# A change to a kernel

A Trainium2 kernel in raw Bass. Each change is traced through the code before it is run; then its result is given, and at the end why.

## The inputs

From the reference program:

~~~python
kernel_name = 'mk_xattn_ffn_d4_seqx_r8_c213b9'
~~~

The reference program's inputs, by name, type and shape:

~~~text
x: float32 [32, 64, 128]
ctx_1024: float32 [32, 64, 128]
_lenS2: int32 [32]
mask_BxS2_bk0: bool [32, 64]
L0_xattn_igate_w: float32 [4, 384]
L0_xattn_igate_b: float32 [4]
L0_xattn_fgate_w: float32 [4, 384]
L0_xattn_fgate_b: float32 [4]
L0_xattn_out_w: float32 [128]
L0_ffn_router_w: float32 [8, 128]
L0_ffn_w1: float32 [8, 256, 128]
L0_ffn_b1: float32 [8, 256]
L0_ffn_w2: float32 [8, 128, 256]
L0_ffn_b2: float32 [8, 128]
L1_xattn_Wq: float32 [128, 1024]
L1_xattn_Wk: float32 [128, 1024]
L1_xattn_Wv: float32 [128, 1024]
L1_xattn_Wo: float32 [1024, 128]
L1_xattn_q_norm_w: float32 [64]
L1_xattn_k_norm_w: float32 [64]
L1_ffn_gate_w: float32 [8, 128]
L1_ffn_up_w: float32 [8, 128, 128]
L1_ffn_up_b: float32 [8, 128]
L1_ffn_down_w: float32 [8, 128, 128]
L1_ffn_down_b: float32 [8, 128]
L1_ffn_sh_up_w: float32 [128, 128]
L1_ffn_sh_up_b: float32 [128]
L1_ffn_sh_down_w: float32 [128, 128]
L1_ffn_sh_down_b: float32 [128]
L2_xattn_sa_wq: float32 [128, 1024]
L2_xattn_sa_wk: float32 [128, 1024]
L2_xattn_sa_wv: float32 [128, 1024]
L2_xattn_sa_wo: float32 [1024, 128]
L2_xattn_sa_bo: float32 [128]
L2_xattn_ca_wq: float32 [128, 1024]
L2_xattn_ca_wk: float32 [128, 1024]
L2_xattn_ca_wv: float32 [128, 1024]
L2_xattn_ca_wo: float32 [1024, 128]
L2_xattn_ca_bo: float32 [128]
L2_xattn_ln1_g: float32 [128]
L2_xattn_ln1_b: float32 [128]
L2_xattn_ln2_g: float32 [128]
L2_xattn_ln2_b: float32 [128]
L2_xattn_ln3_g: float32 [128]
L2_xattn_ln3_b: float32 [128]
L2_xattn_fc1_w: float32 [128, 512]
L2_xattn_fc1_b: float32 [512]
L2_xattn_fc2_w: float32 [512, 128]
L2_xattn_fc2_b: float32 [128]
L2_ffn_ternary_weight: int32 [128, 128]
L2_ffn_bias: float32 [128]
L2_ffn_act_scale: float32 []
L3_xattn_Wq: float32 [128, 128]
L3_xattn_bq: float32 [128]
L3_xattn_Wk: float32 [128, 128]
L3_xattn_bk: float32 [128]
L3_xattn_Wv: float32 [128, 128]
L3_xattn_bv: float32 [128]
L3_xattn_Wo: float32 [128, 128]
L3_xattn_bo: float32 [128]
L3_ffn_W_in: float32 [128, 512]
L3_ffn_b_in: float32 [512]
L3_ffn_W_out: float32 [512, 128]
L3_ffn_b_out: float32 [128]
~~~

## The kernel

This version passes the check below. Parts that the changes do not touch are left out, as marked.

~~~python
from contextlib import ExitStack
import concourse.bass as bass
from concourse import mybir
F32 = mybir.dt.float32
I32 = mybir.dt.int32
U32 = mybir.dt.uint32
U8 = mybir.dt.uint8
ALU = mybir.AluOpType
ACT = mybir.ActivationFunctionType
AX = mybir.AxisListType.X
ABSMAX = bass.bass_isa.ReduceOp.absmax
P = 128
B, S, D = 32, 64, 128
T = B * S
TILES = T // P
PAIRS = TILES // 2
PT = 2 * P
# ... lines 18 to 35 left out
class Stage:
    def __init__(self, index, units, before, sems, reps=PAIRS, ring=6):
# ... lines 38 to 42 left out
        self.per = {e: sum(1 for _, k in units if k == e) for e in "av"}
        self.ring = ring
    def bank(self, name):
        return self.names.index(name) % self.ring
    def filled(self, p, name):
        return p * len(self.units) + (self.filled0 + self.names.index(name) + 1)
# ... lines 49 to 54 left out
    def emptied_before(self, p, name):
        return self._emptied(p, self.names.index(name), 1)
# ... lines 57 to 62 left out
def build_program(nc, wpack, x_in, ctx_in, ctxT_in, rows_in, moeb_in, lens_in, mask_in, tern_in, scale_in, out,
                  layers=8):
    es = ExitStack()
    with es:
        def sb(name, shape, dt=F32):
            return es.enter_context(nc.sbuf_tensor(name, shape, dt))
# ... lines 69 to 71 left out
        wcol, at = {}, 0
        for name, n in SECTIONS:
            wcol[name] = (at, n)
            at += n
        def w(name):
            a, n = wcol[name]
            return W[:, a:a + n]
        x_all = sb("x_all", [P, TILES, D])
        xT_all = sb("xT_all", [P, T])
        ctxT_all = sb("ctxT_all", [P, T])
        tok_all = sb("tok_all", [P, TILES, D])
        neg_len = sb("neg_len", [P, T])
        neg_mask = sb("neg_mask", [P, T])
        rows = sb("rows", [P, len(ROWS), D])
        moeb = sb("moeb", [9, 2, D])
        ternw = sb("ternw", [P, D])
# ... lines 88 to 90 left out
        xn = sb("xn", [P, 2, D])
        xr = sb("xr", [P, 2, D])
# ... lines 93 to 98 left out
        work = sb("work", [P, 12288])
        small = sb("small", [P, 512])
        iota8 = sb("iota8", [P, 16])
        ix = sb("ix", [P, 2, 8], U32)
        row1 = sb("row1", [P, 1])
        row2 = sb("row2", [P, 1])
        row1h = sb("row1h", [P, 4])
        negrow2 = sb("negrow2", [P, 4])
# ... lines 107 to 112 stand in the diff
        iseq = sb("iseq", [P, S])
        lensf = sb("lensf", [P, B])
        actscale = sb("actscale", [P, 2])
        amax = sb("amax", [P, 16])
        warm = sb("warm", [P, 2])
        big = es.enter_context(nc.psum_tensor("banks", [P, 8, 512], F32))
        def bank(i):
            return big[:, i, :]
# ... lines 121 to 124 left out
        tern_i = work[:, 10304:10304 + D].bitcast(I32)
        def row(name, n=2):
            i = ROWS.index(name)
            return rows[:, i:i + 1, :].to_broadcast([P, n, D])
# ... lines 129 to 138 left out
        banks_filled = sem("banks_filled")
        act_emptied = sem("act_emptied")
        dve_emptied = sem("dve_emptied")
# ... lines 142 to 152 left out
        sems = {"a": act_emptied, "v": dve_emptied}
        stages = []
        def stage(units, reps=PAIRS):
            s = Stage(len(stages), units, stages[-1] if stages else None, sems, reps)
            stages.append(s)
            return s
        def pipelined(these, mixing, inputs, late, tail=[]):
            s = stage([])
            s.pro = stage(inputs + late, 1)
            s.body = stage(these + inputs + mixing + late + tail, PAIRS - 1)
            s.epi = stage(these + mixing + tail, 1)
            return s
        first = stage([("none", "a")])
        first.units = []
        first.per = {"a": 0, "v": 0}
        lstm = stage([])
        lstm_units = [("gates", "a"), ("argD", "v"), ("maxD", "a"), ("qk", "v"), ("num", "a")]
        lstm.pro = stage([("gates", "a")], 1)
        lstm.body = stage(lstm_units, PAIRS - 1)
        lstm.epi = stage([u for u in lstm_units if u[0] != "gates"], 1)
# ... lines 173 to 186 left out
        moe0 = stage(moe_units(8, 4, 2))
        scores4 = [(f"s{u}{half}", "v") for u in range(2) for half in range(2)]
        mixing8 = [(f"{k}{u}{n}", "a") for k in "po" for u in range(2) for n in range(2)]
        values4 = [(f"v{c}", "a") for c in range(4)]
        att1 = pipelined(scores4, mixing8, [(f"tok{u}{c}", "a") for u in range(2) for c in range(4)],
                         values4 + [(f"turn{u}{c}", "av"[c % 2]) for u in range(2) for c in range(4)])
        moe1 = stage(moe_units(5, 5, 2))
        satt = pipelined(scores4, mixing8, [(f"qk{c}", "a") for c in range(8)], values4)
# ... lines 195 to 207 stand in the diff
                8: [hid3, out3]}
        run = [s for k in range(layers + 1) for s in plan[k]]
        weight_group = {lstm: 0, moe0: 1, att1: 2, moe1: 3}
        class Handoff:
            def __init__(self, name, n):
                self.sem, self.n = sem(name), n
            def at(self, p, k):
                return self.sem, p * self.n + k
        main = (st[:], mv[:], var[:], rstd[:])
        inner = (small[:, 0:12].rearrange("p (u n) -> p u n", u=2), small[:, 12:16].rearrange("p (u n) -> p u n", u=2),
                 small[:, 16:18], small[:, 18:20])
# ... lines 219 to 250 left out
        def turn_normed(pe, g):
            pe.wait_ge(xn_ready, g)
            pe.wait_ge(xt_stored, g)
            for u in range(2):
                ins = pe.transpose(xtbank[:, u * P:(u + 1) * P], xn[:, u, :], ident[:])
            ins.then_inc(xt_filled, 1)
        settled = sem("settled")
        def settle(pe):
            pe.sem_inc(settled, 1)
        def store_turned(act, g, p):
            act.wait_ge(xt_filled, g + BUMP)
            act.activation(cols(xT_all, p), xtbank, ACT.Copy).then_inc(xt_stored, 1)
        def g_of(s, p):
            return p + PAIRS * stages_run.index(s)
# ... lines 265 to 267 left out
        def before(eng, p):
            return eng.snap((p + (PAIRS - 1)) & (PAIRS - 1))
# ... lines 270 to 319 left out
        def steps_lstm(eng, part):
            s = lstm
            for ring, this, nxt in ((s.pro, False, True), (s.body, True, True), (s.epi, True, False)):
                if eng is nc.tensor:
                    eng.wait_ge(act_emptied, ring.base["a"])
                    eng.wait_ge(dve_emptied, ring.base["v"])
# ... lines 326 to 331 left out
        def lstm_tensor(pe):
            s = lstm
            gw = w("gates").rearrange("p (k n) -> p k n", k=6)
            def part(ring, i, p, this, nxt, last=True):
                if nxt:
                    pe.wait_ge(xt_stored, g_of(s, p) + 3 - PAIRS)
                    settle(pe)
                    pe.wait_ge(*ring.bank_free(i, "gates"))
                    bk = bank(ring.bank("gates"))
# ... lines 341 to 347 left out
                if this:
                    pe.wait_ge(*h_lstm["operands"].at(p, 1))
                    pe.wait_ge(*h_lstm["rows"].at(p, 1))
# ... lines 351 to 363 left out
                    pe.wait_ge(staged, g_of(s, p) + 1 - PAIRS)
                    settle(pe)
                    pe.wait_ge(*ring.bank_free(i, "qk"))
# ... lines 367 to 373 left out
                if this:
                    pe.wait_ge(*ring.emptied(i, "qk"))
# ... lines 376 to 378 left out
                    bk = bank(ring.bank("num"))
# ... lines 380 to 392 left out
        def lstm_scalar(act):
            s = lstm
            def part(ring, i, p, this, nxt, last=True):
                if nxt:
                    act.wait_ge(banks_filled, ring.filled(i, "gates"))
                    bk = bank(ring.bank("gates"))
                    act.activation(lstm_ig, bk[:, 0:PT], ACT.Identity, bias=w("gate_bias")[:, 0:1])
                    act.activation(lstm_z, bk[:, PT:2 * PT], ACT.Identity,
                                   bias=w("gate_bias")[:, 1:2]).then_inc(act_emptied, 1)
                if this and last:
                    store_turned(act, g_of(s, p - 1), before(act, p - 1 if isinstance(p, int) else p + (PAIRS - 1)))
                if this:
                    act.wait_ge(*ring.emptied(i, "argD"))
                    act.wait_ge(banks_filled, ring.filled(i, "maxD"))
                    m8 = bank(ring.bank("maxD"))[:, 0:PT].rearrange("p (u h r) -> p u h r", u=2, h=4)
                    act.activation(lstm_em.rearrange("p (u h) -> p u h", u=2), m8[:, :, :, 0], ACT.Exp,
                                   scale=-1.0).then_inc(act_emptied, 1)
                    act.activation(lstm_D, lstm_D, ACT.Exp).then_inc(h_lstm["D"].sem, 1)
                if nxt:
                    act.wait_ge(*h_lstm["abs"].at(p + 1, 1))
                    act.activation(lstm_e, lstm_e, ACT.Exp, scale=-1.0)
                    act.drain()
                    act.activation(lstm_e, lstm_e, ACT.Ln, bias=1.0).then_inc(h_lstm["ln"].sem, 1)
                if this:
                    act.wait_ge(banks_filled, ring.filled(i, "num"))
                    act.activation(lstm_h, bank(ring.bank("num"))[:, 0:264].rearrange("p (g e) -> p g e", e=33),
                                   ACT.Copy).then_inc(act_emptied, 1)
                if nxt:
                    act.activation(lstm_v[:, :, :, 0:32], pair(tok_all, p + 1).rearrange("p u (h e) -> p u h e", h=4),
                                   ACT.Copy)
                    act.wait_ge(*h_lstm["scans"].at(p + 1, 1))
                    act.activation(lstm_L, lstm_g, ACT.Identity, scale=row1[:], bias=row2[:])
                    for h in range(2):
                        ins = act.activation(lstm_R[:, h, :], lstm_G, ACT.Identity, scale=negrow2[:, h:h + 1],
                                             bias=row1h[:, h:h + 1])
                    ins.then_inc(h_lstm["operands"].sem, 1)
# ... lines 429 to 433 left out
        def lstm_vector(v):
# ... lines 435 to 439 left out
            def scans(p):
                v.wait_ge(*h_lstm["ln"].at(p, 1))
# ... lines 442 to 455 left out
            def exponent(ring, i):
                v.wait_ge(banks_filled, ring.filled(i, "argD"))
                v.tensor_tensor(lstm_D.rearrange("p (g k) -> p g k", g=8),
                                bank(ring.bank("argD")).rearrange("p (g k) -> p g k", g=8),
                                causal[:, None, :].to_broadcast([P, 8, S]), ALU.add).then_inc(dve_emptied, 1)
            def decayed(ring, i, p):
                v.wait_ge(*h_lstm["D"].at(p, 1))
                v.wait_ge(banks_filled, ring.filled(i, "qk"))
                v.scalar_tensor_tensor(out=lstm_C, in0=bank(ring.bank("qk")), scalar=32.0 ** -0.5, in1=lstm_D,
                                       op0=ALU.mult, op1=ALU.mult).then_inc(dve_emptied, 1)
            def divided(ring, i, p):
                v.wait_ge(*ring.emptied(i, "num"))
                v.scalar_tensor_tensor(out=lstm_hv, in0=lstm_h[:, :, 32], scalar=-1.0, in1=lstm_h[:, :, 32],
                                       op0=ALU.mult, op1=ALU.max)
                v.drain()
                v.tensor_tensor(lstm_hv, lstm_hv, lstm_em, ALU.max)
                v.drain()
                v.tensor_scalar(lstm_hv, lstm_hv, 1e-8, None, ALU.add)
                v.drain()
                v.reciprocal(lstm_hr, lstm_hv)
                v.drain()
                v.tensor_tensor(lstm_n, lstm_h[:, :, 0:32], lstm_hr[:, :, None].to_broadcast([P, 8, 32]), ALU.mult)
                v.drain()
                v.reduce_sum(lstm_hm, lstm_n, AX)
                v.drain()
                v.tensor_scalar(lstm_hm, lstm_hm, 1.0 / 32, None, ALU.mult)
                v.drain()
                v.tensor_tensor(lstm_n, lstm_n, lstm_hm[:, :, None].to_broadcast([P, 8, 32]), ALU.subtract)
                v.drain()
                v.tensor_tensor(lstm_n2, lstm_n, lstm_n, ALU.mult)
                v.drain()
                v.reduce_sum(lstm_hs, lstm_n2, AX)
                v.drain()
                v.tensor_scalar(lstm_hs, lstm_hs, 1.0 / 32, 1e-5, ALU.mult, ALU.add).then_inc(h_lstm["hvar"].sem, 1)
            def scaled(p):
                v.wait_ge(*h_lstm["hroot"].at(p, 1))
# ... lines 492 to 499 left out
            def ending(p):
                v.wait_ge(xt_filled, g_of(s, p) + BUMP)
# ... lines 502 to 533 left out
        def moe(tag, s, pre, experts, chunks, func, layer):
# ... lines 535 to 544 left out
            def tensor(pe):
                pe.wait_ge(weights_in[weight_group[s]], 16)
                with pe.Fori(0, PAIRS) as p:
                    g = g_of(s, p)
                    pe.wait_ge(staged, g + 1 - PAIRS)
                    for n, name in enumerate(s.names):
                        if name == "combT":
                            pe.wait_ge(*comb_ready.at(p, 1))
                        pe.wait_ge(*s.bank_free(p, name))
                        bk = bank(s.bank(name))
# ... lines 555 to 588 left out
            def scalar(act):
                with act.Fori(0, PAIRS) as p:
                    for name in ups:
                        j = int(name[2:])
                        act.wait_ge(banks_filled, s.filled(p, name))
                        for c in range(2 * j, min(2 * j + 2, nch)):
                            ins = act.activation(hT[:, c, :], bank(s.bank(name))[:, (c % 2) * PT:(c % 2 + 1) * PT],
                                                 func, bias=w(pre + "_upb")[:, c:c + 1])
                        ins.then_inc(act_emptied, 1)
                    store_turned(act, g_of(s, p), before(act, p))
            def vector(v):
                def sort(p):
                    v.wait_ge(banks_filled, s.filled(p, "route"))
                    v.tensor_copy(lg, bank(s.bank("route"))[:, 0:16].rearrange("p (u e) -> p u e", u=2)) \
                        .then_inc(dve_emptied, 1)
# ... lines 604 to 613 left out
                def weigh(p):
                    v.wait_ge(*given.at(p, 1))
# ... lines 616 to 641 left out
                def combine(p):
                    v.drain()
                    for name in s.names[1:]:
                        if name.startswith("up"):
                            continue
                        v.wait_ge(banks_filled, s.filled(p, name))
                        if name == "combT":
                            v.tensor_copy(combT[0:experts, :], bank(s.bank(name))[0:experts, 0:PT]) \
                                .then_inc(dve_emptied, 1)
# ... lines 651 to 653 left out
                        bk = bank(s.bank(name)).rearrange("p (u e d) -> p u e d", u=2, e=2)
# ... lines 655 to 657 left out
                        ins.then_inc(dve_emptied, 1)
# ... lines 659 to 670 left out
                def ending(p):
                    v.wait_ge(xt_filled, g_of(s, p) + BUMP)
# ... lines 673 to 693 left out
            def pool(g, p):
                g.wait_ge(*asked.at(p, 1))
# ... lines 696 to 704 left out
        pT = work[:, 8192:10240].rearrange("p (u c t) -> p u c t", u=2, c=8)
        oT = work[:, 10240:12288].rearrange("p (u c t) -> p u c t", u=2, c=8)
        mxs = small[:, 0:32].rearrange("p (u g) -> p u g", u=2)
        rs = small[:, 32:64].rearrange("p (u g) -> p u g", u=2)
        ssq = small[:, 64:128]
        rsq = small[:, 128:192]
        def soft_in(v, s, i, p, u, neg, h):
            every = sm[:, u, :].rearrange("p (g k) -> p g k", k=S)
            if neg is not None:
                for half in range(2):
                    v.wait_ge(banks_filled, s.filled(i, f"s{u}{half}"))
                    v.tensor_tensor(sm[:, u, 512 * half:512 * half + 512].rearrange("p (c k) -> p c k", k=P),
                                    bank(s.bank(f"s{u}{half}")).rearrange("p (c k) -> p c k", k=P),
                                    cols(neg, p)[:, None, u * P:(u + 1) * P].to_broadcast([P, 4, P]), ALU.add) \
                        .then_inc(dve_emptied, 1)
                v.drain()
                v.reduce_max(mxs[:, u, :], every, AX)
                v.drain()
                v.tensor_tensor(every, every, mxs[:, u, :, None].to_broadcast([P, 16, S]), ALU.subtract) \
                    .then_inc(h["arg"].sem, 1)
                return
            for half in range(2):
                v.wait_ge(banks_filled, s.filled(i, f"s{u}{half}"))
                v.reduce_max(mxs[:, u, 8 * half:8 * half + 8],
                             bank(s.bank(f"s{u}{half}")).rearrange("p (g k) -> p g k", k=S), AX)
            v.drain()
            for half in range(2):
                v.tensor_tensor(every[:, 8 * half:8 * half + 8, :],
                                bank(s.bank(f"s{u}{half}")).rearrange("p (g k) -> p g k", k=S),
                                mxs[:, u, 8 * half:8 * half + 8, None].to_broadcast([P, 8, S]), ALU.subtract) \
                    .then_inc(dve_emptied, 1)
            v.drain().then_inc(h["arg"].sem, 1)
        def soft_exp(act, p, u, scale, h):
            act.wait_ge(*h["arg"].at(p, u + 1))
            act.activation(sm[:, u, :], sm[:, u, :], ACT.Exp, scale=scale).then_inc(h["exp"].sem, 1)
        def soft_out(v, p, u, h):
            every = sm[:, u, :].rearrange("p (g k) -> p g k", k=S)
            v.wait_ge(*h["exp"].at(p, u + 1))
            v.reduce_sum(rs[:, u, :], every, AX)
            v.drain()
            v.reciprocal(rs[:, u, :], rs[:, u, :])
# ... lines 746 to 753 stand in the diff
                for c in range(4):
                    ins = pe.transpose(bank(s.bank(name))[:, c * P:(c + 1) * P],
                                       sm[:, u, 512 * half + c * P:512 * half + (c + 1) * P], ident[:])
                ins.then_inc(banks_filled, 1)
        def store_probs(act, s, i, u):
            for half in range(2):
                act.wait_ge(banks_filled, s.filled(i, f"p{u}{half}"))
                act.activation(pT[:, u, 4 * half:4 * half + 4, :].rearrange("p c t -> p (c t)"),
                               bank(s.bank(f"p{u}{half}")), ACT.Copy).then_inc(act_emptied, 1)
        def steps(eng, s, part):
            for ring, this, nxt in ((s.pro, False, True), (s.body, True, True), (s.epi, True, False)):
                if eng is nc.tensor:
                    eng.wait_ge(act_emptied, ring.base["a"])
                    eng.wait_ge(dve_emptied, ring.base["v"])
                if ring is s.body:
# ... lines 769 to 773 left out
        def attention(tag, s, wq, wk, wv, wo, normed, group, neg, end):
            h = {k: Handoff(f"{tag}_{k}", 2) for k in ("arg", "exp", "prob")}
            if normed:
                h["var"] = Handoff(f"{tag}_variances", 1)
                h["root"] = Handoff(f"{tag}_roots", 1)
                h["scaled"] = Handoff(f"{tag}_scaled", 2)
            wq, wk, wv = (w(n).rearrange("p (c f) -> p c f", f=P) for n in (wq, wk, wv))
            wo = w(wo).rearrange("p (c f) -> p c f", f=D)
# ... lines 782 to 788 left out
            def scores(pe, s, i, u):
                for half in range(2):
                    name = f"s{u}{half}"
                    pe.wait_ge(*s.bank_free(i, name))
                    settle(pe)
                    bk = bank(s.bank(name))
                    for c in range(4):
                        hp = 4 * half + c
                        for b in range(2):
                            for par in range(2):
                                r0, t0 = par * S, (2 * u + b) * S
# ... lines 800 to 803 left out
            def project(pe, s, i):
# ... lines 805 to 813 left out
                for c in range(8):
                    wt, src = (wq, xs) if c < 4 else (wk, vsrc)
                    pe.wait_ge(*s.bank_free(i, f"qk{c}"))
# ... lines 817 to 828 left out
            def turn_qk(pe, s, i, p):
                for u in range(2):
                    pe.wait_ge(*h["scaled"].at(p, u + 1))
                    for c in range(4):
                        pe.wait_ge(*s.bank_free(i, f"turn{u}{c}"))
                        for j in range(4):
                            a = (4 * (c % 2) + j) * P
                            ins = pe.transpose(bank(s.bank(f"turn{u}{c}"))[:, j * P:(j + 1) * P],
                                               tok(u, c // 2)[:, a:a + P], ident[:])
                        ins.then_inc(banks_filled, 1)
            def mix(pe, s, i, u):
                pe.wait_ge(*s.emptied(i, f"p{u}1"))
                settle(pe)
                for b in range(2):
                    name = f"o{u}{b}"
                    pe.wait_ge(*s.bank_free(i, name))
                    settle(pe)
                    bk = bank(s.bank(name))
                    for hp in range(8):
                        for par in range(2):
                            ins = pe.matmul(bk[par * S:(par + 1) * S, hp * S:(hp + 1) * S],
                                            vv[b * S:(b + 1) * S, u, (2 * hp + par) * S:(2 * hp + par + 1) * S],
                                            pT[b * S:(b + 1) * S, u, hp, par * S:(par + 1) * S],
                                            start=True, stop=True)
                    ins.then_inc(banks_filled, 1)
            def tensor(pe):
                def result(ring, i):
                    for u in range(2):
                        if i is not None:
                            pe.wait_ge(*ring.emptied(i, f"o{u}1"))
                        for c in range(8):
                            ins = pe.matmul(ybank[:, u, :], oT[:, u, c, :], wo[:, c, :], start=(c == 0),
                                            stop=(c == 7))
                    ins.then_inc(y_filled, 1)
                def part(ring, i, p, this, nxt, last=True):
                    if this:
                        if ring is s.body:
                            pe.wait_ge(*ring.emptied_before(i, "turn12" if normed else "qk7"))
                            if normed:
                                pe.wait_ge(*ring.emptied_before(i, "turn13"))
                        settle(pe)
                        scores(pe, ring, i, 0)
                        scores(pe, ring, i, 1)
                    if nxt:
                        pe.wait_ge(staged, g_of(s, p) + 2 - PAIRS)
                        project(pe, ring, i)
# ... lines 875 to 885 stand in the diff
                        values(pe, ring, i)
                    if nxt and normed:
                        turn_qk(pe, ring, i, p + 1)
                    if this:
                        turn_normed(pe, g_of(s, p))
                    if not nxt:
# ... lines 892 to 894 left out
            def scalar(act):
                def part(ring, i, p, this, nxt, last=True):
                    def projected(name):
# ... lines 898 to 900 left out
                        act.wait_ge(banks_filled, ring.filled(i, name))
                        if normed:
                            u, k, half = int(name[3]), c // 2, 512 * (c % 2)
                            act.activation(tok(u, k)[:, half:half + 512], bank(ring.bank(name)), ACT.Copy)
                            act.activation(squares(u, k)[:, half:half + 512], bank(ring.bank(name)), ACT.Square) \
                                .then_inc(act_emptied, 1)
                        else:
                            dst = (qT if c < 4 else kT)[:, 2 * (c % 4):2 * (c % 4) + 2, :]
                            act.activation(dst.rearrange("p c t -> p (c t)"), bank(ring.bank(name)), ACT.Copy) \
                                .then_inc(act_emptied, 1)
                    names = [n for n in s.pro.names if n.startswith("tok" if normed else "qk")]
                    for name in names[0:1]:
                        projected(name)
                    if this:
                        soft_exp(act, p, 0, scale, h)
                    for name in names[1:4]:
                        projected(name)
                    if this:
                        soft_exp(act, p, 1, scale, h)
                    for name in names[4:]:
                        projected(name)
                    if this:
                        store_probs(act, ring, i, 0)
                        store_probs(act, ring, i, 1)
                    if nxt:
                        if normed:
                            act.wait_ge(*h["var"].at(p + 1, 1))
# ... lines 928 to 930 left out
                    if this:
                        for u in range(2):
                            for b in range(2):
                                act.wait_ge(banks_filled, ring.filled(i, f"o{u}{b}"))
                                act.activation(oT[:, u, :, b * S:(b + 1) * S],
                                               bank(ring.bank(f"o{u}{b}")).rearrange("p (c q) -> p c q", q=S),
                                               ACT.Copy).then_inc(act_emptied, 1)
                    if nxt:
                        if ring is s.pro and tag == "sa":
                            act.wait_ge(xn_ready, g_of(s, 0))
                        for c in range(4):
                            act.wait_ge(banks_filled, ring.filled(i, f"v{c}"))
                            act.activation(vv[:, c // 2, 512 * (c % 2):512 * (c % 2) + 512], bank(ring.bank(f"v{c}")),
                                           ACT.Copy).then_inc(act_emptied, 1)
                    if nxt and normed:
                        for u in range(2):
                            for c in (0, 2):
                                name = f"turn{u}{c}"
                                act.wait_ge(banks_filled, ring.filled(i, name))
                                dst = (qT if c < 2 else kT)[:, 0:4, u * P:(u + 1) * P]
                                act.activation(dst, bank(ring.bank(name)).rearrange("p (c t) -> p c t", t=P),
                                               ACT.Copy, scale=w("a1_norm")[:, c // 2:c // 2 + 1]) \
                                    .then_inc(act_emptied, 1)
# ... lines 954 to 956 left out
            def vector(v):
# ... lines 958 to 965 left out
                def divide(p):
                    v.wait_ge(*h["root"].at(p, 1))
# ... lines 968 to 973 left out
                def turned(ring, i):
                    for u in range(2):
                        for c in (1, 3):
                            name = f"turn{u}{c}"
                            v.wait_ge(banks_filled, ring.filled(i, name))
                            dst = (qT if c < 2 else kT)[:, 4:8, u * P:(u + 1) * P]
                            v.tensor_scalar(dst, bank(ring.bank(name)).rearrange("p (c t) -> p c t", t=P),
                                            w("a1_norm")[:, c // 2:c // 2 + 1], None, ALU.mult) \
                                .then_inc(dve_emptied, 1)
# ... lines 983 to 1013 left out
        def end_residual(bias=None):
# ... lines 1015 to 1020 left out
            def second_part(v, s, p):
                v.wait_ge(xt_filled, g_of(s, p) + BUMP)
                norm_apply(v, xr, xn, root(s, p, 1)).then_inc(xn_ready, 1)
            return first_part, second_part
        def end_decoder(gain, shift, bias):
# ... lines 1026 to 1030 left out
            def second_part(v, s, p):
                v.wait_ge(xt_filled, g_of(s, p) + BUMP)
# ... lines 1033 to 1038 left out
                v.tensor_tensor(pair(tok_all, p), xn[:], row(bias), ALU.add).then_inc(xn_ready, 1)
# ... lines 1040 to 1042 left out
        def ffn_tensor(pe):
            s = ffn2
            pe.wait_ge(xn_ready, g_of(s, 0))
            def up(p):
                pe.wait_ge(staged, g_of(s, p) + 1 - PAIRS)
                up_product(pe, s, p, w("fc1"), xs)
                pe.drain().then_inc(inputs_used, 1)
            def down(p):
                pe.wait_ge(*s.emptied(p, "up1"))
                pe.wait_ge(*y_read.at(p, 1))
# ... lines 1053 to 1076 left out
        def ffn_scalar(act):
            s = ffn2
            def hidden(p):
                for j in range(2):
                    act.wait_ge(banks_filled, s.filled(p, f"up{j}"))
# ... lines 1082 to 1084 left out
                    ins.then_inc(act_emptied, 1)
# ... lines 1086 to 1090 left out
        def ffn_vector(v):
            s = ffn2
            def outer(p):
                v.wait_ge(xt_filled, g_of(s, p) + BUMP)
# ... lines 1095 to 1127 left out
        def tern_tensor(pe):
            s = tern
            pe.wait_ge(converted, 1)
            for p in range(PAIRS):
                pe.wait_ge(*tern_ready.at(p, 1))
# ... lines 1133 to 1140 left out
        def tern_vector(v):
# ... lines 1142 to 1145 left out
            v.reciprocal(actscale[:, 1:2], actscale[:, 0:1])
            def quantised(half):
                v.wait_ge(xt_stored, g_of(s, PAIRS // 2 * (half + 1)) + 1 - PAIRS)
# ... lines 1149 to 1165 left out
            def step(p, half=None):
# ... lines 1167 to 1174 left out
                v.wait_ge(xt_filled, g_of(s, p) + BUMP)
                norm_apply(v, xr, xn, root(s, p, 1)).then_inc(xn_ready, 1)
            v.wait_ge(tern_filled, 1)
            v.drain().then_inc(inputs_used, PAIRS)
            quantised(0)
            v.drain().then_inc(tern_ready.sem, 1)
            step(0, half=1)
            with v.Fori(1, PAIRS) as p:
# ... lines 1183 to 1193 stand in the diff
        def steps3(eng, part):
            s = att3
            for ring in (s.pro, s.one, s.body, s.epi):
                if eng is nc.tensor:
                    eng.wait_ge(act_emptied, ring.base["a"])
                    eng.wait_ge(dve_emptied, ring.base["v"])
                if ring is s.pro:
                    part(ring, 0, -1, None)
                elif ring is s.one:
                    part(ring, 0, 0, 1)
                elif ring is s.body:
# ... lines 1205 to 1209 left out
        def att3_tensor(pe):
            s = att3
            def heads(ring, i, p, name):
                pe.wait_ge(*h3["values"].at(p, 1))
                settle(pe)
                pe.wait_ge(*ring.bank_free(i, name))
                settle(pe)
# ... lines 1217 to 1225 stand in the diff
                pe.wait_ge(*ring.emptied(i, source))
                settle(pe)
                pe.wait_ge(*ring.bank_free(i, name))
                for u in range(2):
                    ins = pe.transpose(bank(ring.bank(name))[:, u * P:(u + 1) * P], o3[:, u, :], ident[:])
                ins.then_inc(banks_filled, 1)
# ... lines 1232 to 1234 left out
                    ins = pe.matmul(ybank[:, u, :], o3T[:, u * P:(u + 1) * P], w("l3_wo"), start=True, stop=True)
                ins.then_inc(y_filled, 1)
            def part(ring, i, p, turn):
                if ring is not s.pro:
                    for u in range(2):
                        pe.wait_ge(*h3["spread"].at(p, u + 1))
# ... lines 1241 to 1255 stand in the diff
                    pe.wait_ge(*ring.bank_free(i, "qk"))
                    bk = bank(ring.bank("qk"))
                    pe.matmul(bk[:, 0:PT], w("l3_wq"), cols(xT_all, p + 1), start=True, stop=True)
                    pe.matmul(bk[:, PT:2 * PT], w("l3_wk"), cols(ctxT_all, p + 1), start=True, stop=True) \
# ... lines 1260 to 1270 stand in the diff
                settle(pe)
                for c in range(4):
                    for half in range(2):
                        ins = pe.matmul(bank(ring.bank("v"))[half * S:(half + 1) * S, c * D:(c + 1) * D],
                                        cs[:, c * S:(c + 1) * S], w("l3_wv"), start=True, stop=True)
# ... lines 1276 to 1286 stand in the diff
                    settle(pe)
                    heads(ring, i, p, "o_last")
                    heads_turned(ring, i, "oT_last", "o_last")
                    result(ring, i, "oT_last")
# ... lines 1291 to 1358 stand in the diff
        q_ready = Handoff("q_ready", 1) if layers == 8 else None
        hq_ready = Handoff("hq_ready", 1) if layers == 8 else None
        amax_asked = sem("amax_asked")
        amax_given = sem("amax_given")
        LAST = PAIRS * (len(run) - 1)
        def round16(v, ap, src, sc):
# ... lines 1365 to 1367 left out
        def hid3_tensor(pe):
            s = hid3
            turn_normed(pe, LAST)
# ... lines 1371 to 1375 left out
        def hid3_scalar(act):
            s = hid3
            store_turned(act, LAST, PAIRS - 1)
            with act.Fori(0, PAIRS // 4) as quad:
                for k in range(4):
                    p = quad * 4 + k
                    for j in range(2):
                        act.wait_ge(banks_filled, s.filled(p, f"up{j}"))
                        for i in range(2):
                            ins = act.activation(hid[:, 2 * j + i, bass.ds(PT * p, PT)],
                                                 bank(s.bank(f"up{j}"))[:, i * PT:(i + 1) * PT],
                                                 ACT.Gelu, bias=w("l3_inb")[:, 2 * j + i:2 * j + i + 1])
                        ins.then_inc(act_emptied, 1)
        def scales(v, m, sc, inv, top):
            v.tensor_scalar(m, m, 1e-8, None, ALU.max)
            v.drain()
            v.reciprocal(sc, m)
# ... lines 1393 to 1396 left out
        def quantise_weights(v):
            v.wait_ge(weights_in[4], 16)
            wo4 = w("l3_out").rearrange("p (c f) -> p c f", f=D)
# ... lines 1400 to 1424 left out
        def hid3_vector(v):
# ... lines 1426 to 1432 left out
            v.tensor_reduce(amax[:, 0:1], amax[:, 4:6], AX, ALU.max).then_inc(amax_asked, 1)
# ... lines 1434 to 1445 left out
            v.tensor_reduce(amax[:, 0:1], small[:, 0:PAIRS], AX, ALU.max).then_inc(amax_asked, 1)
# ... lines 1447 to 1455 left out
        def out3_scalar(act):
            act.wait_ge(hq_scale_known, 1)
            with act.Fori(0, PAIRS // 4) as quad:
                for k in range(4):
                    units = hid[:, :, bass.ds(PT * (quad * 4 + k), PT)]
                    act.activation(units, units, ACT.Copy, scale=amax[:, 2:3]).then_inc(hq_scaled.sem, 1)
        def out3_tensor(pe):
            with pe.Fori(0, PAIRS // 2) as j:
                for k in range(2):
                    pe.wait_ge(*hq_ready.at(2 * j + k, 1))
                    down_product(pe, w("l3_out"), hqs[k], (ybank, xtbank.rearrange("p (u d) -> p u d", u=2))[k])
        def out3_vector(v):
            s = out3
            def rounding(p, k):
                v.wait_ge(*hq_scaled.at(p, 1))
# ... lines 1471 to 1488 left out
        if lstm in run:
            for k, n in (("rows", 1), ("operands", 1), ("scans", 1), ("abs", 1), ("ln", 1), ("D", 1), ("hvar", 1), ("hroot", 1)):
                h_lstm[k] = Handoff("lstm_" + k, n)
            def lstm_pool(g, p):
                g.wait_ge(*h_lstm["hvar"].at(p, 1))
# ... lines 1494 to 1509 left out
        if att3 in run:
# ... lines 1511 to 1683 left out
        def _(v):
            v.memset(parity[:], 0.0)
# ... lines 1686 to 1688 left out
            v.memset(parity[0:S, 0:1], 1.0)
            v.memset(parity[S:P, 1:2], 1.0)
            v.memset(quarter[:], 0.0)
            v.drain()
            for h in range(4):
                v.memset(quarter[32 * h:32 * h + 32, h:h + 1], 1.0)
            v.memset(restart[:, 0:PT:S], 0.0)
            v.memset(restart_neg[:, 0:PT:S], -NEG)
            v.wait_ge(consts_made, 1)
# ... lines 1698 to 1703 stand in the diff
            v.drain().then_inc(dve_emptied, BUMP)
            first_vector(v)
            v.wait_ge(rest_in, 96)
            v.tensor_scalar(lstm_ow, row("out_w"), 1.0, None, ALU.add)
            masks(v)
            for s in run:
# ... lines 1710 to 1713 left out
        def _(act):
            act.drain().then_inc(xt_stored, 1)
            act.wait_ge(consts_made, 1)
            act.drain().then_inc(act_emptied, BUMP)
            for p in range(PAIRS - 1):
                store_turned(act, p + 1, p)
# ... lines 1720 to 1722 left out
        def _(pe):
            pe.wait_ge(consts_made, 1)
            with pe.Fori(0, PAIRS - 1) as p:
                turn_normed(pe, p + 1)
            for s in run:
                pe.wait_ge(act_emptied, s.base["a"])
                pe.wait_ge(dve_emptied, s.base["v"])
# ... lines 1730 to 1788 left out
~~~

## The check

Each version is built for the chip and then run in the instruction-level simulator with its race detector on. The run must end, and the outputs must be finite and agree with the reference within bounds. A version can fail by a data race, a semaphore race, a deadlock, NaN or inf, wrong values, a read of memory that it has not written, or a refusal by the build. The simulator fills memory that was never written with NaN and refuses most reads of bytes that still belong to an earlier tile.

## Change 1, to the kernel above

~~~diff
--- before.py
+++ after.py
@@ -107,6 +107,7 @@
         quarter = sb("quarter", [P, 4])
         parity = sb("parity", [P, 2])
         headmask = sb("headmask", [P, 16])
+        headmask8 = sb("headmask8", [P, 8])
         causal = sb("causal", [P, S])
         restart = sb("restart", [P, PT])
         restart_neg = sb("restart_neg", [P, PT])
@@ -195,13 +196,13 @@
         catt = pipelined(scores4, mixing8, [(f"qk{c}", "a") for c in range(8)], values4)
         ffn2 = stage([("up0", "a"), ("up1", "a")])
         tern = stage([])
-        turned4 = [("p00", "a"), ("p01", "a"), ("p10", "a"), ("p11", "a")]
         att3 = stage([])
         att3.pro = stage([("qk", "a")], 1)
-        att3.one = stage(scores4 + [("qk", "a"), ("v", "v")] + turned4, 1)
-        att3.body = stage(scores4 + [("qk", "a"), ("o", "a"), ("v", "v"), ("oT", "a")] + turned4, PAIRS - 2)
-        att3.epi = stage(scores4 + [("o", "a"), ("v", "v"), ("oT", "a")] + turned4 + [("o_last", "a"),
-                                                                                  ("oT_last", "a")], 1)
+        att3.one = stage(scores4 + [("qk", "a"), ("p00", "a"), ("p01", "a"), ("v", "v"), ("p10", "a"), ("p11", "a")], 1)
+        att3.body = stage(scores4 + [("o", "v"), ("qk", "a"), ("p00", "a"), ("p01", "a"), ("oT", "a"), ("v", "v"),
+                                   ("p10", "a"), ("p11", "a")], PAIRS - 2)
+        att3.epi = stage(scores4 + [("o", "v"), ("p00", "a"), ("p01", "a"), ("oT", "a"), ("v", "v"), ("p10", "a"),
+                                    ("p11", "a"), ("o_last", "v"), ("oT_last", "a")], 1)
         hid3 = stage([("up0", "a"), ("up1", "a")])
         out3 = stage([])
         plan = {0: [], 1: [lstm], 2: [moe0], 3: [att1], 4: [moe1], 5: [satt, catt, ffn2], 6: [tern], 7: [att3],
@@ -746,8 +747,8 @@
             v.drain()
             v.tensor_tensor(every, every, rs[:, u, :, None].to_broadcast([P, 16, S]), ALU.mult) \
                 .then_inc(h["prob"].sem, 1)
-        def probs_turned(pe, s, i, p, u, h):
-            pe.wait_ge(*h["prob"].at(p, u + 1))
+        def probs_turned(pe, s, i, p, u, ready):
+            pe.wait_ge(*ready.at(p, u + 1))
             for half in range(2):
                 name = f"p{u}{half}"
                 pe.wait_ge(*s.bank_free(i, name))
@@ -875,11 +876,11 @@
                     if this:
                         if not nxt:
                             result(ring, None)
-                        probs_turned(pe, ring, i, p, 0, h)
+                        probs_turned(pe, ring, i, p, 0, h["prob"])
                         if last and nxt:
                             pe.wait_ge(*ring.emptied_before(i, "o11"))
                             result(ring, None)
-                        probs_turned(pe, ring, i, p, 1, h)
+                        probs_turned(pe, ring, i, p, 1, h["prob"])
                         mix(pe, ring, i, 0)
                         mix(pe, ring, i, 1)
                     if nxt:
@@ -1183,11 +1184,13 @@
                 step(p)
         q3 = work[:, 0:256]
         k3 = work[:, 256:512]
-        vx = work[:, 1024:1536].rearrange("p (u b n) -> p u b n", u=2, b=2)
+        vx = work[:, 512:1088].rearrange("p (g n) -> p g n", n=18)
+        vx5 = work[:, 512:1088].rearrange("p (u b c n) -> p u b c n", u=2, b=2, c=8)
+        rs3 = small[:, 32:64].rearrange("p (g a) -> p g a", a=2)
         o3 = work[:, 1536:1792].rearrange("p (u d) -> p u d", u=2)
         o3T = work[:, 1792:2048]
-        kx = work[:, 2048:6144].rearrange("p (u b h k) -> p u b h k", u=2, b=2, h=16)
-        h3 = {k: Handoff(f"l3_{k}", 2) for k in ("arg", "exp", "prob")}
+        kx = work[:, 2048:4096].rearrange("p (c h k) -> p c h k", c=4, h=8)
+        h3 = {k: Handoff(f"l3_{k}", 2) for k in ("arg", "exp")}
         h3["values"] = Handoff("l3_values", 1)
         h3["spread"] = Handoff("l3_spread", 2)
         end3 = end_residual("l3_bout")
@@ -1217,9 +1220,9 @@
                 for u in range(2):
                     for b in range(2):
                         for hp in range(8):
-                            a = u * D + hp * 16
-                            ins = pe.matmul(bank(ring.bank(name))[b * S:(b + 1) * S, a:a + 16],
-                                            pT[:, u, hp, b * S:(b + 1) * S], vx[:, u, b, hp * 16:hp * 16 + 16],
+                            a = (8 * u + hp) * 18
+                            ins = pe.matmul(bank(ring.bank(name))[b * S:(b + 1) * S, a:a + 18],
+                                            pT[:, u, hp, b * S:(b + 1) * S], vx5[:, u, b, hp, :],
                                             start=True, stop=True)
                 ins.then_inc(banks_filled, 1)
             def heads_turned(ring, i, name, source):
@@ -1241,15 +1244,22 @@
                         for half in range(2):
                             pe.wait_ge(*ring.bank_free(i, f"s{u}{half}"))
                             settle(pe)
-                            for b in range(2):
-                                t0 = (2 * u + b) * S
-                                ins = pe.matmul(bank(ring.bank(f"s{u}{half}"))[b * S:(b + 1) * S, :],
-                                                q3[:, t0:t0 + S],
-                                                kx[:, u, b, 8 * half:8 * half + 8, :].rearrange("p h k -> p (h k)"),
+                        for b in range(2):
+                            c = 2 * u + b
+                            for g in range(2):
+                                ins = pe.matmul(bank(ring.bank(f"s{u}{g}"))[b * S:(b + 1) * S, :],
+                                                q3[g * S:(g + 1) * S, c * S:(c + 1) * S],
+                                                kx[g * S:(g + 1) * S, c, :, :].rearrange("p h k -> p (h k)"),
                                                 start=True, stop=True)
-                            ins.then_inc(banks_filled, 1)
-                if turn:
-                    turn_normed(pe, g_of(s, p) + (1 - turn))
+                                if b:
+                                    ins.then_inc(banks_filled, 1)
+                    if ring is not s.one:
+                        if ring is s.body:
+                            pe.wait_ge(*ring.emptied_before(i, "p11"))
+                            settle(pe)
+                        heads(ring, i, p - 1, "o")
+                if turn == 1:
+                    turn_normed(pe, g_of(s, p))
                 if ring is not s.epi:
                     pe.wait_ge(xt_stored, g_of(s, p) + 3 - PAIRS)
                     settle(pe)
@@ -1260,11 +1270,11 @@
                         .then_inc(banks_filled, 1)
                 if ring is s.pro:
                     return
+                probs_turned(pe, ring, i, p, 0, h3["exp"])
+                if turn == 2:
+                    turn_normed(pe, g_of(s, p) - 1)
                 if ring is not s.one:
-                    if ring is s.body:
-                        pe.wait_ge(*ring.emptied_before(i, "p11"))
-                        settle(pe)
-                    heads(ring, i, p - 1, "o")
+                    heads_turned(ring, i, "oT", "o")
                 pe.wait_ge(staged, g_of(s, p) + 1 - PAIRS)
                 settle(pe)
                 pe.wait_ge(*ring.bank_free(i, "v"))
@@ -1276,11 +1286,8 @@
                 ins.then_inc(banks_filled, 1)
                 pe.drain().then_inc(inputs_used, 1)
                 if ring is not s.one:
-                    heads_turned(ring, i, "oT", "o")
-                probs_turned(pe, ring, i, p, 0, h3)
-                if ring is not s.one:
                     result(ring, i, "oT")
-                probs_turned(pe, ring, i, p, 1, h3)
+                probs_turned(pe, ring, i, p, 1, h3["exp"])
                 if ring is s.epi:
                     turn_normed(pe, g_of(s, p))
                     pe.wait_ge(*ring.emptied(i, "p11"))
@@ -1291,68 +1298,85 @@
             steps3(pe, part)
         def att3_scalar(act):
             s = att3
-            def heads(ring, i, name):
-                act.wait_ge(banks_filled, ring.filled(i, name))
-                act.activation(o3.rearrange("p u d -> p (u d)"), bank(ring.bank(name))[:, 0:PT], ACT.Copy) \
-                    .then_inc(act_emptied, 1)
             def heads_turned(ring, i, name):
                 act.wait_ge(banks_filled, ring.filled(i, name))
                 act.activation(o3T, bank(ring.bank(name))[:, 0:PT], ACT.Identity, bias=w("l3_qkvb")[:, 2:3]) \
                     .then_inc(act_emptied, 1)
+            def queries(ring, i):
+                act.wait_ge(banks_filled, ring.filled(i, "qk"))
+                bk = bank(ring.bank("qk"))
+                act.activation(q3, bk[:, 0:PT], ACT.Identity, bias=w("l3_qkvb")[:, 0:1])
+                act.activation(k3, bk[:, PT:2 * PT], ACT.Identity, bias=w("l3_qkvb")[:, 1:2]) \
+                    .then_inc(act_emptied, 1)
             def part(ring, i, p, turn):
+                if ring is s.pro:
+                    queries(ring, i)
+                    return
+                if turn == 1:
+                    store_turned(act, g_of(s, p), before(act, p))
+                soft_exp(act, p, 0, 8.0 ** -0.5, h3)
                 if ring is not s.epi:
-                    act.wait_ge(banks_filled, ring.filled(i, "qk"))
-                    bk = bank(ring.bank("qk"))
-                    act.activation(q3, bk[:, 0:PT], ACT.Identity, bias=w("l3_qkvb")[:, 0:1])
-                    act.activation(k3, bk[:, PT:2 * PT], ACT.Identity, bias=w("l3_qkvb")[:, 1:2]) \
-                        .then_inc(act_emptied, 1)
-                if ring is s.pro:
-                    return
-                if turn:
-                    store_turned(act, g_of(s, p) + (1 - turn), before(act, p) if turn == 1 else p - 2)
-                soft_exp(act, p, 0, 8.0 ** -0.5, h3)
+                    queries(ring, i)
                 soft_exp(act, p, 1, 8.0 ** -0.5, h3)
+                for half in range(2):
+                    act.wait_ge(banks_filled, ring.filled(i, f"p0{half}"))
+                    act.activation(pT[:, 0, 4 * half:4 * half + 4, :].rearrange("p c t -> p (c t)"),
+                                   bank(ring.bank(f"p0{half}")), ACT.Copy).then_inc(act_emptied, 1)
+                if turn == 2:
+                    store_turned(act, g_of(s, p) - 1, p - 2)
                 if ring is not s.one:
-                    heads(ring, i, "o")
                     heads_turned(ring, i, "oT")
-                store_probs(act, ring, i, 0)
-                store_probs(act, ring, i, 1)
+                for half in range(2):
+                    act.wait_ge(banks_filled, ring.filled(i, f"p1{half}"))
+                    act.activation(pT[:, 1, 4 * half:4 * half + 4, :].rearrange("p c t -> p (c t)"),
+                                   bank(ring.bank(f"p1{half}")), ACT.Copy).then_inc(act_emptied, 1)
                 if ring is s.epi:
                     store_turned(act, g_of(s, p), p - 1)
-                    heads(ring, i, "o_last")
                     heads_turned(ring, i, "oT_last")
             steps3(act, part)
         def att3_pool(g, ring, i):
             g.wait_ge(*ring.emptied(i, "qk"))
             for u in range(2):
-                for b in range(2):
-                    t0 = (2 * u + b) * S
-                    ins = g.tensor_tensor(kx[:, u, b, :, :], k3[:, None, t0:t0 + S].to_broadcast([P, 16, S]),
-                                          headmask[:, :, None].to_broadcast([P, 16, S]), ALU.mult)
-                ins.then_inc(h3["spread"].sem, 1)
+                g.tensor_tensor(kx[:, 2 * u:2 * u + 2, :, :],
+                                k3[:, u * P:(u + 1) * P].rearrange("p (b k) -> p b k", b=2)[:, :, None, :]
+                                .to_broadcast([P, 2, 8, S]),
+                                headmask8[:, None, :, None].to_broadcast([P, 2, 8, S]), ALU.mult) \
+                    .then_inc(h3["spread"].sem, 1)
         def att3_vector(v):
             s = att3
+            def divided(ring, i, name):
+                v.wait_ge(banks_filled, ring.filled(i, name))
+                heads = bank(ring.bank(name))[:, 0:288].rearrange("p (g n) -> p g n", n=18)
+                v.reciprocal(rs3, heads[:, :, 16:18])
+                v.drain()
+                v.tensor_tensor(o3.rearrange("p u (c a e) -> p (u c) a e", a=2, e=8),
+                                heads[:, :, 0:16].rearrange("p g (a e) -> p g a e", a=2),
+                                rs3[:, :, :, None].to_broadcast([P, 16, 2, 8]), ALU.mult).then_inc(dve_emptied, 1)
             def part(ring, i, p, turn):
                 if ring is s.pro:
+                    v.tensor_copy(vx[:, :, 16:18], parity[:, None, :].to_broadcast([P, 32, 2]))
                     return
                 v.drain()
                 soft_in(v, ring, i, p, 0, None, h3)
+                if turn == 2:
+                    end3[1](v, s, p - 2)
                 soft_in(v, ring, i, p, 1, None, h3)
-                soft_out(v, p, 0, h3)
-                soft_out(v, p, 1, h3)
+                if ring is not s.one:
+                    divided(ring, i, "o")
                 v.wait_ge(banks_filled, ring.filled(i, "v"))
-                v.tensor_tensor(vx.rearrange("p u b (c a e) -> p (u b c) a e", c=8, a=2),
+                v.tensor_tensor(vx[:, :, 0:16].rearrange("p g (a e) -> p g a e", a=2),
                                 bank(ring.bank("v")).rearrange("p (g a e) -> p g a e", a=2, e=8),
                                 parity[:, None, :, None].to_broadcast([P, 32, 2, 8]), ALU.mult) \
                     .then_inc(dve_emptied, 1)
                 v.drain().then_inc(h3["values"].sem, 1)
                 if ring is not s.one:
                     end3[0](v, s, p - 1)
+                if ring is s.epi:
                     end3[1](v, s, p - 1)
+                    divided(ring, i, "o_last")
+                    end3[0](v, s, p)
+                    end3[1](v, s, p)
             steps3(v, part)
-            v.drain()
-            end3[0](v, s, PAIRS - 1)
-            end3[1](v, s, PAIRS - 1)
         hid = work[:, 0:4 * T].rearrange("p (c t) -> p c t", c=4)
         hqs = [work[:, 4 * T + 1024 * k:4 * T + 1024 * k + 4 * PT].rearrange("p (c t) -> p c t", c=4) for k in range(2)]
         wsc = w("m0_up")[:, 0:1536]
@@ -1698,6 +1722,7 @@
             v.reduce_sum(row1[:], ident[:, 0:P:32], AX)
             v.reduce_sum(row2[:], ident[:, 1:P:32], AX)
             v.tensor_copy(row1h[:], ident[:, 0:P:32])
+            v.reduce_sum(headmask8[:], headmask[:].rearrange("p (g j) -> p j g", j=8), AX)
             v.tensor_scalar(negrow2[:], ident[:, 1:P:32], -1.0, None, ALU.mult)
             v.drain().then_inc(xt_filled, BUMP)
             v.drain().then_inc(y_read.sem, 1)
~~~

### Trace

1. The diff, hunk by hunk.
- New SBUF tensor `headmask8` [128, 8].
- Unit lists of `att3.one`, `body` and `epi` are reordered; "o" and "o_last" move from "a" to "v".
- `probs_turned` takes the handoff as `ready`; the `attention` callers pass `h["prob"]`.
- `vx` becomes `work[:, 512:1088]` (32 × 18); new `vx5` and `rs3 = small[:, 32:64]`; `kx` becomes `work[:, 2048:4096]`; `h3["prob"]` is removed.
- `heads` writes 18 columns per (u, hp).
- Score matmuls use 64-partition operands at `g * S`, one bank per g; `heads("o")` moves up.
- `probs_turned`, `turn_normed` and `heads_turned` are reordered on PE.
- ACT: `heads` removed, `queries` moved, `pT` copies inlined.
- Pool: one 4-D `tensor_tensor` per u.
- DVE: `soft_out` removed, `divided` added, parity columns in `vx`, `end3[1]` delayed when turn is 2.
- Setup: `reduce_sum` into `headmask8`.

2. Fill and empty order. Body banks (index mod 6): s00 0, s01 1, s10 2, s11 3, o 4, qk 5, p00 0, p01 1, oT 2, v 3, p10 4, p11 5.
- PE fills s00, s01 (both at b=1, g=0 then g=1), s10, s11, o, qk, p00, p01, oT, v, p10, p11. This matches the list.
- ACT empties qk, p00, p01, oT, p10, p11, and DVE empties the four s banks, o, v. Both match.
- `one` and `epi` follow their own lists the same way, ending in `epi` with o_last (DVE) and oT_last (ACT).

3. Shapes and banks.
- `vx`: 576 = 32 × 18, and `vx5` = 2·2·8·18.
- `heads`: the largest `a` is 15·18 = 270, ending at 288, inside 512.
- Scores: lhsT [64, 64], rhs [64, 512], output 64 partitions × 512, one bank.
- Can two row tiles meet in one bank? The Trainium skill, "PSUM — Partial Sum Buffer", forbids different row tiles in one bank at once. Row tile g writes only `s{u}{g}`, so they stay in separate banks.
- `divided` takes one PSUM tensor input per instruction, and Pool touches SBUF only.
- `heads` (128 rows) now follows the 64-row matmuls with a `settle` between them, directly in the body and inside `heads` itself.

4. Values. Partition 64g + r belongs to head 8g + j. If `headmask` marks r//8, the sum over g gives the within-half mask. The lines that fill `headmask` are left out. Columns 16:18 of `vx` hold parity, so the matmul returns the sums per head parity, and `rs3` divides by them. The maximum is still subtracted, so each sum is at least 1 and the reciprocal is finite. The `reduce_sum` follows `v.wait_ge(consts_made, 1)`.

5. Deadlock over the transposes. The loop line of `steps3` is left out; the diff uses turn 1 in `one` and turn 2 later.
- PE calls `turn_normed` with g(0) at p=0, then g(p)−1 for p=2..7, then g(7) in `epi`. At p=1, g(1)−1 = g(0) would repeat. The passing code uses the same argument, `g_of(s, p) + (1 - turn)`, so the turn value for p=1 lies in the left-out lines.
- At p=2, PE waits for `xn_ready` ≥ g(1), which is pair 0 finished. `end3[1](p-2)` gives it on DVE after `soft_in` u=0, which needs only the s00/s01 fills.
- `end3[1](0)` waits for `xt_filled` g(0)+BUMP, given at p=0.
- ACT `store_turned` sits after the p0 copies, and PE turns after `probs_turned` 0. No cycle appears.

6. `xr` and the `end3` order. `end3[0](p-1)` runs at the end of trip p, and `end3[1](p-1)` runs in trip p+1 before the next `end3[0]`. A single `xr` therefore suffices. In `epi` the order is [1](5), [0](6), [1](6), `divided`, [0](7), [1](7).
- The removed `v.drain()` stood between `end3[1](6)` and `end3[0](7)`.
- `divided(ring, i, "o_last")` now lies between them and contains `v.drain()`, which covers the write of `xr` after its read.

7. Does the `vx` parity write conflict? In `pro`, DVE runs `v.tensor_copy(vx[:, :, 16:18], ...)` with no wait and no drain before it.
- Its later reader is ordered: `v.drain().then_inc(h3["values"].sem, 1)` precedes `heads`.
- The latest earlier users of `work[:, 512:1088]` belong to the `tern` stage, whose buffers are left out.
- DVE's last `tern` step waits on results of PE's last product, but the buffer layout is unseen, so the question cannot be closed.

8. `sm` after removing `soft_out`. PE transposes `sm[:, u]` after `h3["exp"]`. Does the next `soft_in` write wait for those reads?
- It waits for `filled(i+1, "s{u}{half}")`, incremented on a PE matmul issued after the transposes of trip i.
- The Trainium skill, "TensorE: Matmul & The Clock Gate", states that matmuls complete in program order. The write is ordered.

9. `q3` and `k3`.
- ACT `queries` overwrites `q3` after `filled(i, "qk")`, which follows the score matmuls on PE.
- Pool read `k3` before incrementing `spread`, and PE waited on `spread` before the scores.
- Pool rewrites `kx` after `emptied(i, "qk")`, which comes after the scores of trip i. All three orders hold.

10. `o3`, `rs3`, `o3T`.
- DVE writes `o3` and increments `dve_emptied`. PE `heads_turned` waits `ring.emptied(i, "o")`, now on the "v" counter.
- The next write waits for `filled(i+1, "o")`, which follows the transposes.
- The next `reciprocal` into `rs3` has drains between it and the previous read.
- `mxs` (`small` 0:32) does not overlap `rs3` (32:64). The `main` statistics are separate tensors.
- `result` opens with a line that is left out, and ACT rewrites `o3T` only after the next "oT" fill.

11. `pT` and `vx`.
- ACT rewrites `pT[:, 0]` after `filled(i, "p00")`, which follows `heads(p-1)` on PE.
- `heads` reads `pT` after `emptied_before(i, "p11")` in the body.
- In `epi` that wait is skipped, but `steps3` waits for `act_emptied` ≥ `ring.base["a"]`, which covers the last body p11. The first body trip is covered in the same way.
- DVE rewrites `vx` after `filled(i, "v")`, which follows `heads`.

12. DVE neighbours.
- `end3[1](p-2)` follows `v.drain().then_inc(arg)`. Its `norm_apply` reads `xr` and writes `xn`.
- `soft_in` u=1 then writes `mxs[:, 1]`, a different buffer.
- `divided` follows the closing drain of `soft_in`.
- At the start of `one`, `v.drain()` separates the parity copy from what follows.

13. Bank reuse against engine order in the body.
- p00 takes bank 0 after DVE empties s00, and oT takes bank 2 after s10.
- p10 takes bank 4 after `divided`, which runs before the "v" wait.
- p11 takes bank 5 after `queries`.
- In trip i+1, "o" (bank 4) needs p10 of trip i emptied and s10 (bank 2) needs oT emptied; both are earlier ACT work.
- ACT `queries` sits between the two `soft_exp` calls and needs "qk". PE fills it after `heads`, which needs `values` from the previous trip. No cycle forms.

14. Weighing. The printed lines show no certain fault: counts, banks and handoffs agree. The DVE rewrite of `sm` after the PE transposes is closed by `v.wait_ge(banks_filled, s.filled(i, f"s{u}{half}"))`. The unwaited parity copy into `work[:, 512:1088]` remains a possible race that rests on unseen lines. The forecast is a pass.

Verdict before the run: it passes the check (chance of passing: 62 in 100).

### Result

The version passed the check. It also gave the right result on a Trainium2 chip.

## Why change 1 passed

A near version failed with a data race:

~~~text
PsumBankConflict: PSUM bank conflict (core 0): PE WRITE(banks) and the earlier PE WRITE(banks) both use PSUM bank 0, partitions 0-31, and nothing orders them: the earlier instruction is PE instruction #5705 and engine PE is only synchronized with PE instructions through #5704. PSUM collision: two Tensor Engine matmuls from different row tiles (stationary operands at SBUF partitions 0 and 32, tiling mode 32x64) write the same PSUM bank quadrant (partitions 0-63 and 0-63) without ordering. The PE array runs different row tiles of one tiling mode concurrently; on trn2 this is NRT error 1004 (PSUM_COLLISION) at 4 or more fp32 columns per matmul and silently wrong sums at 1-2 columns.
[cut]
~~~

From that version to this one (the hunks that bear on the fault; 4 others are left out):

~~~diff
--- before.py
+++ after.py
@@ -1245,14 +1245,13 @@
                             pe.wait_ge(*ring.bank_free(i, f"s{u}{half}"))
                             settle(pe)
-                        for g in (0, 2, 1, 3):
-                            for b in range(2):
-                                c = 2 * u + b
-                                ins = pe.matmul(bank(ring.bank(f"s{u}{g // 2}"))[b * S:(b + 1) * S,
-                                                                               256 * (g % 2):256 * (g % 2) + 256],
-                                                q3[32 * g:32 * g + 32, c * S:(c + 1) * S],
-                                                kx[32 * g:32 * g + 32, c, :, :].rearrange("p h k -> p (h k)"),
+                        for b in range(2):
+                            c = 2 * u + b
+                            for g in range(2):
+                                ins = pe.matmul(bank(ring.bank(f"s{u}{g}"))[b * S:(b + 1) * S, :],
+                                                q3[g * S:(g + 1) * S, c * S:(c + 1) * S],
+                                                kx[g * S:(g + 1) * S, c, :, :].rearrange("p h k -> p (h k)"),
                                                 start=True, stop=True)
-                            if g % 2:
-                                ins.then_inc(banks_filled, 1)
+                                if b:
+                                    ins.then_inc(banks_filled, 1)
                     if ring is not s.one:
                         if ring is s.body:
~~~

The place most open to a break is the new score loop in `att3_tensor`. Each matmul now contracts over 64 partitions, `q3[g * S:(g + 1) * S, c * S:(c + 1) * S]`, so g = 0 and g = 1 are different row tiles of the array, with no wait between them. The deciding rule is in the Trainium skill, "PSUM — Partial Sum Buffer": different row tiles may not write one bank at the same time, and software must keep them apart. The line that keeps it right is the target `bank(ring.bank(f"s{u}{g}"))`. The bank follows g, so in the body, for u = 0, the tile at partition 0 writes bank 0 and the tile at partition 64 writes bank 1. Both values of b use the same row tile and different output partitions.

The near version cut the operands into four 32-partition tiles and chose the bank by `s{u}{g // 2}`. Tiles g = 0 and g = 1, at partitions 0 and 32, then shared `s{u}0`. The message names this: stationary operands at partitions 0 and 32, tiling mode 32x64, bank 0, output partitions 0-63. Disjoint columns, `256 * (g % 2)`, and the order `(0, 2, 1, 3)` gave no ordering. Message and skill page agree.

The trace in hindsight. Step 3 decided it: "Row tile g writes only `s{u}{g}`", a property the near version lacked. Steps 4, 5, 7 and 10 rested on left-out lines: the `headmask` fill, the `steps3` loop, the `tern` buffers and the opening of `result`. Steps 11 and 13 also assumed the unseen `base` and `bank_free`. The pass settles, for this check, the mask values, the turn count at p = 1 and the unwaited parity copy of step 7; the lines that would show why that copy is safe are not printed.

To carry over. When a matmul's contraction is cut into partition slices such as `q3[g * S:(g + 1) * S, ...]`, list the PSUM bank and output partitions that each slice writes. Two slices of one tiling mode with different start partitions and overlapping output partitions need separate banks, or a wait or an explicit drain between them; disjoint columns of one bank are not enough.
